# A change to a kernel

A Trainium2 kernel in Tile for eight cores. Each change is traced through the code before it is run; then its result is given, and at the end why.

## The inputs

From the reference program:

~~~python
kernel_name = 'mk_conv_preact_d2_conv_nchw32_r4_3a4aba'
~~~

The reference program's inputs, by name, type and shape, before any split over the cores:

~~~text
x: bfloat16 [8, 32, 128, 128]
L0_conv_weight: bfloat16 [32, 32, 3, 3]
L0_conv_bias: bfloat16 [32]
L1_conv_weight1: bfloat16 [32, 32, 36]
L1_conv_weight2: bfloat16 [32, 32, 36]
~~~

## The kernel

This version passes the check below.

~~~python
from contextlib import ExitStack
import numpy as np
from concourse import mybir
import concourse.bass as bass
from concourse.libnrt import PhysicalAddress, get_dma_mask_from_physical, logical_to_physical_core_id
A = mybir.AluOpType
AF = mybir.ActivationFunctionType
X = mybir.AxisListType.X
BF = mybir.dt.bfloat16
F32 = mybir.dt.float32
F16 = mybir.dt.float16
EPS = 1e-5
TAPS = [
    ((1, 1), [(0, 1.0)]),
    ((1, 2), [(15, 0.0317460335791111), (22, 0.9682539701461792)]),
    ((1, 0), [(18, 0.01587301678955555), (19, 0.01587301678955555), (25, 0.4841269850730896), (26, 0.4841269850730896)]),
    ((2, 1), [(16, 0.007936508394777775), (17, 0.02380952425301075), (23, 0.2420634925365448), (24, 0.726190447807312)]),
    ((0, 1), [(20, 0.02380952425301075), (21, 0.007936508394777775), (27, 0.726190447807312), (28, 0.2420634925365448)]),
]
def input_shard_spec():
    return {}
def _consts():
    k = np.arange(128)
    mg1 = (k[:, None] // 2 == k[None] // 2) / 16.0
    mg2 = ((k[:, None] % 32) // 2 == (k[None] % 32) // 2) / (64.0 * 512)
    mi2 = (k[:, None] % 32 == k[None] % 32) / (32.0 * 512)
    return np.concatenate([mg1, mg2, mi2], 1).astype(np.float32)
def kernel(tc, ins, outs):
    nc = tc.nc
    x, w0, b0, w1, w2 = (ins[k] for k in ("x", "L0_conv_weight", "L0_conv_bias", "L1_conv_weight1", "L1_conv_weight2"))
    o = outs[0]
    V, S, G, PE = nc.vector, nc.scalar, nc.gpsimd, nc.tensor
    ET = mybir.EngineType
    cn = nc.inline_tensor(_consts())
    with ExitStack() as es:
        sb = es.enter_context(tc.sbuf_pool(name="sb", bufs=1))
        tp = es.enter_context(tc.sbuf_pool(name="tp", bufs=1))
        t4 = es.enter_context(tc.sbuf_pool(name="t4", bufs=4))
        px = es.enter_context(tc.tile_pool(name="px", bufs=4, space=bass.MemoryType.PSUM))
        py = es.enter_context(tc.tile_pool(name="py", bufs=4, space=bass.MemoryType.PSUM))
        def T(shape, dt, name):
            return sb.tile(shape, dt, name=name)
        def bank(pool=None):
            return (pool or px).tile([128, 512], F32, name="px" if pool in (None, px) else "py")
        pid = nc.sync.partition_id()
        prev = (pid + 7) % 8
        nxt = (pid + 1) % 8
        es.enter_context(tc.manual_schedule(engines={ET.PE, ET.DVE, ET.Activation, ET.Pool, ET.SP}))
        al1 = T([128, 8, 2, 4], F32, "al1")
        alg = [T([128, 8, 4, 2], F32, f"alg{s}") for s in range(2)]
        ali = [T([128, 8, 4, 6], F32, f"ali{s}") for s in range(2)]
        alj = [T([128, 8, 4, 2], F32, f"alj{s}") for s in range(2)]
        rb = [T([128, 8, 4, 512], BF, f"rb{s}") for s in range(2)]
        ob = [T([128, 4, 512], BF, f"ob{s}") for s in range(2)]
        bufs = [al1[:]] + [t[:] for l in (alg, ali, alj, rb) for t in l]
        cc = es.enter_context(tc.collective(replica_groups=[list(range(8))], shared_outs=bufs, sems=35))
        sem = list(cc.sems)
        wn0 = T([32, 32, 9], BF, "wn0")
        wn = T([64, 32, 36], BF, "wn")
        bn = T([32, 1], BF, "bn")
        cst = T([128, 384], F32, "cst")
        S.dma_start(out=wn0[:], in_=w0.rearrange("o i a b -> o i (a b)"))
        S.dma_start(out=bn[:], in_=b0.rearrange("(o u) -> o u", u=1))
        S.dma_start(out=cst[:], in_=cn[:, :])
        mg1, mg2, mi2 = (cst[:, 128 * i:128 * i + 128] for i in range(3))
        xq = [T([128, 22, 128], BF, f"xq{s}") for s in range(2)]
        xr = [T([128, 4, 4, 128], BF, f"xr{s}") for s in range(2)]
        xvs = [x[4 * s:4 * s + 4].rearrange("b c h w -> (b c) h w") for s in range(2)]
        xps = [x[4 * s:4 * s + 4].rearrange("b c h w -> c b h w") for s in range(2)]
        for s in range(2):
            nc.sync.dma_start(out=xq[s][:, 3:19, :], in_=xvs[s][:, bass.ds(pid * 16, 16), :])
        for s in range(2):
            nc.sync.dma_start(out=xq[s][:, 0:3, :], in_=xvs[s][:, bass.ds(prev * 16 + 13, 3), :])
            nc.sync.dma_start(out=xq[s][:, 19:22, :], in_=xvs[s][:, bass.ds(nxt * 16, 3), :])
            if s == 0:
                nc.sync.dma_start(out=wn[0:32], in_=w1[:, :, :])
                nc.sync.dma_start(out=wn[32:64], in_=w2[:, :, :])
        for s in range(2):
            for q in range(4):
                nc.sync.dma_start(out=xr[s][32 * q:32 * q + 32], in_=xps[s][:, :, bass.ds(pid * 16 + 4 * q, 4), :])
        epsb = T([128, 1], F32, "epsb")
        G.memset(epsb[:], EPS)
        warm = T([128, 1], F32, "warm")
        S.activation(warm[:], epsb[:], AF.Abs_reciprocal_sqrt)
        ones = T([128, 128], F32, "ones")
        G.memset(ones[:], 1.0)
        ident = T([128, 128], F32, "ident")
        G.affine_select(out=ident[:], in_=ones[:], pattern=[[-1, 128]], base=0, channel_multiplier=1, compare_op=A.is_equal, fill=0.0)
        idb = T([128, 128], BF, "idb")
        G.tensor_copy(idb[:], ident[:])
        idh = T([32, 32], F16, "idh")
        G.tensor_copy(idh[:], ident[0:32, 0:32])
        sel = T([32, 4, 32], F32, "sel")
        G.tensor_copy(sel[:], ident[0:32, 0:32].unsqueeze(1).to_broadcast([32, 4, 32]))
        c1536 = T([128, 1], F32, "c1536")
        G.memset(c1536[:], 1536.0)
        zero = T([128, 64], F32, "zero")
        G.memset(zero[:], 0.0)
        Q = [T([128, 22, 130], F16, f"q{s}") for s in range(2)]
        Y = [T([128, 4, 8, 130], BF, f"y{s}") for s in range(2)]
        C1 = [T([128, 18, 130], BF, f"c1_{s}") for s in range(2)]
        RL = [T([128, 18, 130], BF, f"rl{s}") for s in range(2)]
        C2 = [T([128, 4, 512], BF, f"c2_{s}") for s in range(2)]
        for s in range(2):
            G.memset(Q[s][:, :, 0:130:129], 1536.0)
            G.memset(RL[s][:, :, 0:130:129], 0.0)
            G.memset(Y[s][:, :, 2:6, 0:130:129], 0.0)
        sw1 = T([32, 1], F32, "sw1")
        V.tensor_reduce(out=sw1[:], in_=wn0[:].rearrange("p a b -> p (a b)"), axis=X, op=A.max, apply_absolute_value=True)
        dsw = T([32, 32], F32, "dsw")
        V.tensor_scalar(out=dsw[:], in0=ident[0:32, 0:32], scalar1=sw1[:], scalar2=None, op0=A.mult)
        psw = bank()
        PE.matmul(psw[:, 0:32], ones[0:32, :], dsw[:], start=True, stop=True)
        swb = T([128, 1], F32, "swb")
        V.reduce_max(out=swb[:], in_=psw[:, 0:32], axis=X)
        isw = T([128, 1], F32, "isw")
        V.reciprocal(out=isw[:], in_=swb[:])
        MAG = 12582912.0
        qf = T([32, 9, 32], F32, "qf")
        qn = T([32, 10, 32], F16, "qn")
        V.tensor_scalar(out=isw[:], in0=isw[:], scalar1=127.0, scalar2=None, op0=A.mult)
        V.tensor_scalar(out=qf[:], in0=wn0[:].rearrange("p i t -> p t i"), scalar1=isw[0:32, :], scalar2=MAG, op0=A.mult, op1=A.add)
        V.tensor_scalar(out=qf[:], in0=qf[:], scalar1=-MAG, scalar2=127.0, op0=A.add, op1=A.min)
        V.tensor_scalar(out=qn[:, 0:9, :], in0=qf[:], scalar1=-127.0, scalar2=None, op0=A.max)
        qs = T([32, 32], F32, "qs")
        V.tensor_reduce(out=qs[:], in_=qn[:, 0:9, :].rearrange("p t i -> p i t"), axis=X, op=A.add)
        V.tensor_scalar(out=qn[:, 9, :], in0=qs[:], scalar1=-1.0, scalar2=None, op0=A.mult)
        off = T([128, 512], F16, "off")
        G.memset(off[:], 1536.0)
        bnf = T([32, 1], F32, "bnf")
        G.tensor_copy(bnf[:], bn[:])
        pbq = bank()
        PE.matmul(pbq[:, 0:1], sel[:].rearrange("p g c -> p (g c)"), bnf[:], start=True, stop=True)
        bcor = T([128, 1], F32, "bcor")
        S.activation(bcor[:], pbq[:, 0:1], AF.Identity)
        pid_g = nc.gpsimd.partition_id()
        mtab = T([128, 2, 8], F32, "mtab")
        G.memset(mtab[:], 1.0)
        G.memset(mtab[:, 0, 0:1], 0.0)
        G.memset(mtab[:, 1, 7:8], 0.0)
        mk = T([128, 2], F32, "mk")
        G.tensor_copy(mk[:], mtab[:, :, bass.ds(pid_g, 1)].rearrange("p a u -> p (a u)"))
        cmk = T([128, 2], F32, "cmk")
        G.tensor_scalar(out=cmk[:], in0=mk[:], scalar1=-1.0, scalar2=1.0, op0=A.mult, op1=A.add)
        bch = T([128, 2], F32, "bch")
        G.tensor_scalar(out=bch[:], in0=mk[:], scalar1=bcor[:], scalar2=0.0, op0=A.mult, op1=A.add)
        cmq = T([128, 2], F32, "cmq")
        G.tensor_scalar(out=cmq[:], in0=cmk[:], scalar1=1536.0, scalar2=None, op0=A.mult)
        st1 = T([128, 2, 4], F32, "st1")
        own = [xq[s][:, 3:19, :].rearrange("p h w -> p (h w)") for s in range(2)]
        for s in range(2):
            for k, op in ((2, A.max), (3, A.min)):
                jm = tp.tile([128, 2048], BF, name="jm")
                V.tensor_scalar(out=jm[:], in0=own[s], scalar1=1.0, scalar2=None, op0=A.mult, op1=op, accum_out=st1[:, s, k:k + 1])
        V.tensor_scalar(out=st1[:, :, 3], in0=st1[:, :, 3], scalar1=-1.0, scalar2=None, op0=A.mult)
        WL0 = T([128, 9, 32], F16, "WL0")
        WL9 = T([128, 4, 32], F16, "WL9")
        WL = [T([128, 5, 32], BF, f"WLd{i}") for i in range(2)]
        junk = T([128, 512], BF, "junk")
        G.memset(junk[:], 0.0)
        def warmup(p, n):
            for _ in range(n):
                PE.matmul(p[:], junk[:, 0:128], junk[:], start=True, stop=True)
        def spread(dst, src, row, e, taps, rep=None):
            p0 = bank()
            for t in range(taps + (rep is not None)):
                for g in range(4):
                    PE.matmul(p0[32 * g:32 * g + 32, 32 * t:32 * t + 32], src[row:row + 32, t, :], e, start=True, stop=True)
            S.activation(dst[:].rearrange("p t o -> p (t o)"), p0[:, 0:32 * taps], AF.Identity)
            if rep is not None:
                S.activation(rep[:], p0[:, 32 * taps:32 * taps + 32].unsqueeze(1).to_broadcast([128, 4, 32]), AF.Identity)
        pf = bank()
        for s in range(2):
            for j in range(16):
                PE.matmul(pf[:, 128 * s:128 * s + 128], own[s][:, 128 * j:128 * j + 128], idb[:], start=j == 0, stop=j == 15)
            jk = tp.tile([128, 2048], BF, name="jk")
            S.activation(jk[:], own[s], AF.Square, scale=float(1.0 / np.sqrt(2048.0)), accum_out=st1[:, s, 1:2])
        fs = T([128, 256], F32, "fs")
        S.activation(fs[:], pf[:, 0:256], AF.Identity, scale=1.0 / 2048)
        pm1 = bank()
        for s in range(2):
            PE.matmul(pm1[:, s:s + 1], fs[:, 128 * s:128 * s + 128], ones[:, 0:1], start=True, stop=True)
        S.activation(st1[:, :, 0], pm1[:, 0:2], AF.Identity)
        spread(WL0, qn, 0, idh[:], 9, WL9)
        def exch(al, st, k):
            cc.remote_dma_broadcast_einops(al, st, remote_sem=sem[k], repeat="R p f -> S p R f")
            cc.wait_inc(sem[k], 16, acquire=[al])
        def fl(ap):
            return ap.rearrange("p r a b -> p r (a b)")
        exch(fl(al1[:]), st1[:].rearrange("p s k -> p (s k)"), 0)
        xe = [T([128, 2, 2, 128], BF, f"xe{s}") for s in range(2)]
        ye = [T([128, 2, 2, 128], BF, f"ye{s}") for s in range(2)]
        def xbias(s):
            for i in range(4):
                v = xr[s][:, i]
                G.tensor_scalar(out=v, in0=v, scalar1=1.0, scalar2=bcor[:], op0=A.mult, op1=A.add)
        def xbias_edge(s):
            for e, j in ((0, 1), (1, 19)):
                G.tensor_scalar(out=xe[s][:, e], in0=xq[s][:, j:j + 2, :], scalar1=mk[:, e:e + 1], scalar2=bch[:, e:e + 1], op0=A.mult, op1=A.add)
        xbias(0)
        xbias_edge(0)
        acc = T([64, 5, 32], F32, "acc")
        kn = T([64, 5, 32], BF, "kn")
        for n in range(4):
            for t, (_, terms) in enumerate(TAPS):
                if n < len(terms):
                    k, c = terms[n]
                    dst = kn[:, t, :] if n == len(terms) - 1 else acc[:, t, :]
                    if n == 0:
                        V.tensor_scalar(out=dst, in0=wn[:, :, k], scalar1=c, scalar2=None, op0=A.mult)
                    else:
                        V.scalar_tensor_tensor(out=dst, in0=wn[:, :, k], scalar=c, in1=acc[:, t, :], op0=A.mult, op1=A.add)
        def moments(pref, mat, al, pool=None):
            n, k = al.shape[2], al.shape[3]
            pg = bank(pool)
            PE.matmul(pg[:, 0:8 * n * k], mat, al.rearrange("p r s k -> p (r s k)"), start=True, stop=True)
            mm = T([128, n, 2], F32, pref + "mm")
            V.tensor_reduce(out=mm[:], in_=pg[:, 0:8 * n * k].rearrange("p (r s k) -> p s k r", r=8, s=n)[:, :, 0:2, :], axis=X, op=A.add)
            nv = T([128, n], F32, pref + "nv")
            V.tensor_tensor(out=nv[:], in0=mm[:, :, 0], in1=mm[:, :, 0], op=A.mult)
            V.tensor_tensor(out=nv[:], in0=mm[:, :, 1], in1=nv[:], op=A.subtract)
            sd = T([128, n], F32, pref + "sd")
            S.activation(sd[:], nv[:], AF.Abs_reciprocal_sqrt, bias=epsb[:])
            return mm, sd
        def recip(pref, sd, n):
            return sd
        mx = T([128, 2, 2], F32, "mx")
        V.tensor_reduce(out=mx[:], in_=al1[:, :, :, 2:4].rearrange("p r s k -> p s k r"), axis=X, op=A.max)
        pw = bank(py)
        mm1, sd1 = moments("g1", mg1, al1[:])
        for i in range(2):
            spread(WL[i], kn, 32 * i, idb[32 * i:32 * i + 32, 32 * i:32 * i + 32], 5)
        warmup(pw, 4)
        mean = mm1[:, :, 0]
        va = T([128, 2], F32, "va")
        vb = T([128, 2], F32, "vb")
        nm = T([128, 2], F32, "nm")
        V.tensor_tensor(out=va[:], in0=mx[:, :, 0], in1=mean, op=A.subtract)
        V.tensor_tensor(out=vb[:], in0=mx[:, :, 1], in1=mean, op=A.add)
        V.tensor_scalar(out=nm[:], in0=mean, scalar1=-1.0, scalar2=None, op0=A.mult)
        V.tensor_tensor(out=va[:], in0=va[:], in1=vb[:], op=A.max)
        r1 = recip("g1", sd1, 2)
        vm = T([128, 1], F32, "vm")
        V.tensor_tensor(out=va[:], in0=va[:], in1=r1[:], op=A.mult)
        V.tensor_tensor(out=vm[:], in0=va[:, 0:1], in1=va[:, 1:2], op=A.max)
        dg = T([128, 128], F32, "dg")
        V.tensor_scalar(out=dg[:], in0=ident[:], scalar1=vm[:], scalar2=None, op0=A.mult)
        pd = bank()
        PE.matmul(pd[:, 0:128], ones[:], dg[:], start=True, stop=True)
        warmup(pw, 3)
        sx = T([128, 1], F32, "sx")
        V.reduce_max(out=sx[:], in_=pd[:, 0:128], axis=X)
        isx = T([128, 1], F32, "isx")
        V.reciprocal(out=isx[:], in_=sx[:])
        qa = T([128, 2], F32, "qa")
        V.tensor_scalar(out=qa[:], in0=r1[:], scalar1=isx[:], scalar2=127.0, op0=A.mult, op1=A.mult)
        qb = T([128, 2], F32, "qb")
        for s in range(2):
            V.scalar_tensor_tensor(out=qb[:, s:s + 1], in0=nm[:, s:s + 1], scalar=qa[:, s:s + 1], in1=c1536[:], op0=A.mult, op1=A.add)
        sc = T([128, 1], F32, "sc")
        V.tensor_scalar(out=sc[:], in0=sx[:], scalar1=swb[:], scalar2=1.0 / 16129.0, op0=A.mult, op1=A.mult)
        sch = T([128, 2], F32, "sch")
        G.tensor_scalar(out=sch[:], in0=mk[:], scalar1=sc[:], scalar2=0.0, op0=A.mult, op1=A.add)
        def quant(s, part):
            def p1(lo, hi, act):
                v, i = Q[s][:, lo:hi, 1:129], xq[s][:, lo:hi, :]
                if act:
                    S.activation(v, i, AF.Identity, scale=qa[:, s:s + 1], bias=qb[:, s:s + 1])
                else:
                    V.tensor_scalar(out=v, in0=i, scalar1=qa[:, s:s + 1], scalar2=qb[:, s:s + 1], op0=A.mult, op1=A.add)
            def p2(lo, hi):
                v = Q[s][:, lo:hi, 1:129]
                V.tensor_scalar(out=v, in0=v, scalar1=1663.0, scalar2=1409.0, op0=A.min, op1=A.max)
            def mask(lo, hi, e, eng=V):
                v = Q[s][:, lo:hi, 1:129]
                eng.tensor_scalar(out=v, in0=v, scalar1=mk[:, e:e + 1], scalar2=cmq[:, e:e + 1], op0=A.mult, op1=A.add)
            if part == 0:
                if s == 0:
                    p1(14, 20, True)
                    p1(2, 14, False)
                    p2(2, 14)
                    mask(2, 3, 0)
                    p2(14, 20)
                    mask(19, 20, 1)
                else:
                    p1(2, 20, True)
                    p1(0, 2, True)
                    p1(20, 22, True)
                    p2(2, 20)
            elif part == 1:
                if s == 0:
                    for lo in (0, 20):
                        p1(lo, lo + 2, True)
                else:
                    mask(2, 3, 0)
                    mask(19, 20, 1)
            else:
                for lo in (0, 20):
                    p2(lo, lo + 2)
                for lo, e in ((0, 0), (20, 1)):
                    mask(lo, lo + 2, e, G)
        stg = [T([128, 4, 2], F32, f"stg{s}") for s in range(2)]
        def c0_mm(s, pool, warm=0):
            p = [bank(pool) for _ in range(4)]
            warmup(p[0], warm)
            def taps(lo, hi):
                for n in range(lo, hi):
                    for i in range(4):
                        rows = slice(32 * i, 32 * i + 32)
                        if n == 0:
                            PE.matmul(p[i][:], WL9[rows].rearrange("p g o -> p (g o)"), off[rows, :], start=True, stop=False)
                            continue
                        t = n - 1
                        dy, dx = t // 3, t % 3
                        for q in range(4):
                            b = 4 * q + dy
                            PE.matmul(p[i][32 * q:32 * q + 32, :], WL0[rows, t, :], Q[s][rows, b + 2:b + 6, dx:dx + 128], start=False, stop=n == 9)
            return p, taps
        def c0_edge_mm(s, pool):
            p = bank(pool)
            for n in range(10):
                t = n - 1
                dy, dx = t // 3, t % 3
                for i in range(4):
                    rows = slice(32 * i, 32 * i + 32)
                    if n == 0:
                        PE.matmul(p[rows, :], WL9[rows, 0, :], off[rows, :], start=True, stop=False)
                    else:
                        rhs = Q[s][rows, dy:dy + 20, dx:dx + 128].rearrange("p (a b) w -> p a b w", b=2)[:, 0:10:9]
                        PE.matmul(p[rows, :], WL0[rows, t, :], rhs, start=False, stop=n == 9)
            return p
        def c0_own(s, p, i):
            yo = Y[s][:, i, 2:6, 1:129]
            V.scalar_tensor_tensor(out=yo, in0=p[i][:].rearrange("p (a w) -> p a w", w=128), scalar=sc[:], in1=xr[s][:, i],
                                   op0=A.mult, op1=A.add, accum_out=stg[s][:, i, 0:1])
            jk = t4.tile([128, 4, 128], BF, name="jk4")
            S.activation(jk[:], yo, AF.Square, accum_out=stg[s][:, i, 1:2])
        def c0_halo(s):
            y = Y[s][:].rearrange("p i a w -> p i (a w)")
            nc.sync.dma_start(out=y[32:128, :, 1:259], in_=y[0:96, :, 521:779])
            nc.sync.dma_start(out=y[0:96, :, 781:1039], in_=y[32:128, :, 261:519])
        def c0_exch(s):
            exch(fl(alg[s][:]), stg[s][:].rearrange("p a b -> p (a b)"), 1 + s)
        def c0_edge(s, p):
            for e in range(2):
                V.scalar_tensor_tensor(out=ye[s][:, e], in0=p[:, 256 * e:256 * e + 256].rearrange("p (a w) -> p a w", w=128), scalar=sch[:, e:e + 1], in1=xe[s][:, e], op0=A.mult, op1=A.add)
        def c0_edge_copy(s):
            for e in range(2):
                for i in range(4):
                    d, v = Y[s][96 * e:96 * e + 32, i, 6 * e:6 * e + 2, 1:129], ye[s][32 * i:32 * i + 32, e]
                    if i < 2:
                        G.tensor_copy(d, v)
                    else:
                        S.activation(d, v, AF.Identity)
        W1s = [T([128, 4, 5, 32], BF, f"W1_{s}") for s in range(2)]
        mob = [T([128, 4, 2], BF, f"mob{s}") for s in range(2)]
        def gn2(s):
            mm, sd = moments(f"g2{s}", mg2, alg[s][:], px if s else py)
            G.tensor_tensor(out=Y[s][:, :, :, 0:130:129], in0=zero[:].rearrange("p (i a b) -> p i a b", i=4, b=2),
                            in1=mm[:, :, 0:1].unsqueeze(3).to_broadcast([128, 4, 8, 2]), op=A.add)
            for e in range(2):
                G.tensor_scalar(out=mob[s][:, :, e], in0=mm[:, :, 0], scalar1=cmk[:, e:e + 1], scalar2=0.0, op0=A.mult, op1=A.add)
            r = recip(f"g2{s}", sd, 4)
            for i in range(4):
                V.tensor_scalar(out=W1s[s][:, i], in0=WL[0][:], scalar1=r[:, i:i + 1], scalar2=None, op0=A.mult)
        def c1_own(s, pool, warm=0):
            p = [bank(pool) for _ in range(4)]
            warmup(p[0], warm)
            for t, ((dy, dx), _) in enumerate(TAPS):
                for q in range(4):
                    rows = slice(32 * q, 32 * q + 32)
                    for i in range(4):
                        last = t == 4 and q in (1, 2)
                        PE.matmul(p[q][32 * i:32 * i + 32, :], W1s[s][rows, i, t, :], Y[s][rows, i, 1 + dy:5 + dy, dx:dx + 128], start=t == 0, stop=last)
            for i in range(4):
                for q, t, e, c in ((0, 4, 0, 0), (3, 3, 1, 384)):
                    rows = slice(32 * q, 32 * q + 32)
                    PE.matmul(p[q][32 * i:32 * i + 32, c:c + 128], W1s[s][rows, i, t, :], mob[s][rows, i, e:e + 1].to_broadcast([32, 128]), start=False, stop=True)
            return p
        bsi = [T([128, 4, 6], F32, f"bsi{s}") for s in range(2)]
        def c1_post(s, p):
            def rows(q):
                return C1[s][:, 1 + 4 * q:5 + 4 * q, 1:129]
            for q in (0, 2, 1, 3):
                if q == 1:
                    V.bn_stats(out=bsi[s][:, 1, :], in_=p[1][:])
                    V.bn_stats(out=bsi[s][:, 0, :], in_=rows(0))
                    V.bn_stats(out=bsi[s][:, 2, :], in_=rows(2))
                S.activation(rows(q), p[q][:].rearrange("p (a w) -> p a w", w=128), AF.Identity)
        def c1_post2(s):
            V.bn_stats(out=bsi[s][:, 3, :], in_=C1[s][:, 13:17, 1:129])
            exch(fl(ali[s][:]), bsi[s][:].rearrange("p a b -> p (a b)"), 3 + s)
        def c1_halo(s, pool):
            p = [bank(pool) for _ in range(2)]
            for t, ((dy, dx), _) in enumerate(TAPS):
                for e, q, b in ((0, 0, 0), (1, 3, 5)):
                    rows = slice(32 * q, 32 * q + 32)
                    for i in range(4):
                        PE.matmul(p[e][32 * i:32 * i + 32, 0:128], W1s[s][rows, i, t, :], Y[s][rows, i, b + dy, dx:dx + 128], start=t == 0, stop=t == 4)
            for e in range(2):
                S.activation(C1[s][:, 17 * e, 1:129], p[e][:, 0:128], AF.Identity, scale=mk[:, e:e + 1])
        W2a = [T([128, 5, 32], BF, f"W2a{s}") for s in range(2)]
        W2b = [T([128, 5, 32], BF, f"W2b{s}") for s in range(2)]
        moi = [T([128, 2], BF, f"moi{s}") for s in range(2)]
        def in1(s):
            mv = T([128, 2], F32, f"imv{s}")
            V.bn_aggr(out=mv[:], in_=ali[s][:].rearrange("p r a b -> p (r a b)"))
            m = mv[:, 0:1]
            sd = T([128, 1], F32, f"isd{s}")
            S.activation(sd[:], mv[:, 1:2], AF.Abs_reciprocal_sqrt, bias=epsb[:])
            V.tensor_scalar(out=RL[s][:, 1:17, 1:129], in0=C1[s][:, 1:17, 1:129], scalar1=m, scalar2=0.0, op0=A.subtract, op1=A.max)
            G.tensor_scalar(out=C1[s][:, :, 0:130:129], in0=zero[:, 0:36].rearrange("p (a b) -> p a b", b=2), scalar1=1.0, scalar2=m, op0=A.mult, op1=A.add)
            G.tensor_scalar(out=moi[s][:], in0=cmk[:], scalar1=m, scalar2=0.0, op0=A.mult, op1=A.add)
            nmk = T([128, 2], F32, f"nmk{s}")
            G.tensor_scalar(out=nmk[:], in0=mk[:], scalar1=m, scalar2=-1.0, op0=A.mult, op1=A.mult)
            r = sd
            V.tensor_scalar(out=W2a[s][:], in0=WL[1][:], scalar1=r[:], scalar2=0.2, op0=A.mult, op1=A.mult)
            V.tensor_scalar(out=W2b[s][:], in0=WL[1][:], scalar1=r[:], scalar2=0.8, op0=A.mult, op1=A.mult)
            for e in range(2):
                V.tensor_scalar(out=RL[s][:, 17 * e, 1:129], in0=C1[s][:, 17 * e, 1:129], scalar1=nmk[:, e:e + 1], scalar2=0.0, op0=A.add, op1=A.max)
        stj = [T([128, 4, 2], F32, f"stj{s}") for s in range(2)]
        def c2_mm(s, pool, gate=None, warm=0, fill=0):
            p = [bank(pool) for _ in range(4)]
            for _ in range(fill):
                PE.matmul(p[0][:, 0:16], junk[:, 0:128], junk[:, 0:16], start=True, stop=True)
            if gate is not None:
                PE.matmul(p[0][:], junk[:, 0:128], gate, start=True, stop=True)
            warmup(p[0], warm)
            def part(k):
                src, w = ((C1[s], W2a[s]), (RL[s], W2b[s]))[k]
                for t, ((dy, dx), _) in enumerate(TAPS):
                    for i in range(4):
                        rows = slice(32 * i, 32 * i + 32)
                        for q in range(4):
                            PE.matmul(p[i][32 * q:32 * q + 32, :], w[rows, t, :], src[rows, 4 * q + dy:4 * q + dy + 4, dx:dx + 128], start=k == 0 and t == 0, stop=k == 1 and t == 4)
                if k == 0:
                    for i in range(4):
                        rows = slice(32 * i, 32 * i + 32)
                        for q, t, e, c in ((0, 4, 0, 0), (3, 3, 1, 384)):
                            PE.matmul(p[i][32 * q:32 * q + 32, c:c + 128], W2a[s][rows, t, :], moi[s][rows, e:e + 1].to_broadcast([32, 128]), start=False, stop=False)
            return p, part
        def c2_post(s, p):
            def sq(i, v):
                jk = t4.tile([128, 512], BF, name="jk5")
                V.scalar_tensor_tensor(out=jk[:], in0=v, scalar=1.0, in1=v, op0=A.mult, op1=A.mult, accum_out=stj[s][:, i, 1:2])
            for i in range(4):
                S.activation(C2[s][:, i, :], p[i][:], AF.Identity, accum_out=stj[s][:, i, 0:1])
                if i < 3:
                    sq(i, C2[s][:, i, :])
                else:
                    jk = t4.tile([128, 512], BF, name="jk6")
                    S.activation(jk[:], C2[s][:, i, :], AF.Square, accum_out=stj[s][:, i, 1:2])
            exch(fl(alj[s][:]), stj[s][:].rearrange("p a b -> p (a b)"), 5 + s)
        def in2(s, pool):
            mm, r = moments(f"i2{s}", mi2, alj[s][:], pool)
            ab = T([128, 4, 4], F32, f"jab{s}")
            V.scalar_tensor_tensor(out=ab[:, 1, :], in0=mm[:, :, 0], scalar=-0.8, in1=r[:], op0=A.mult, op1=A.mult)
            V.tensor_scalar(out=ab[:, 0, :], in0=r[:], scalar1=0.8, scalar2=None, op0=A.mult)
            V.tensor_scalar(out=ab[:, 2, :], in0=r[:], scalar1=0.2, scalar2=None, op0=A.mult)
            V.tensor_scalar(out=ab[:, 3, :], in0=ab[:, 1, :], scalar1=0.25, scalar2=None, op0=A.mult)
            return ab
        def fin(s, ab, mid=None):
            zs = [t4.tile([128, 512], BF, name="c2n") for _ in range(4)]
            rs = [t4.tile([128, 512], BF, name="rl2") for _ in range(4)]
            for i in range(4):
                c = C2[s][:, i, :]
                S.activation(rs[i][:], c, AF.Relu, bias=ab[:, 1, i:i + 1], scale=ab[:, 0, i:i + 1])
                if i < 3:
                    (G if i == 2 else V).tensor_scalar(out=zs[i][:], in0=c, scalar1=ab[:, 2, i:i + 1], scalar2=ab[:, 3, i:i + 1], op0=A.mult, op1=A.add)
            def addy(i):
                v = zs[i][:].rearrange("p (a w) -> p a w", w=128)
                V.tensor_tensor(out=v, in0=v, in1=Y[s][:, i, 2:6, 1:129], op=A.add)
            def addr(i):
                V.tensor_tensor(out=ob[s][:, i, :], in0=zs[i][:], in1=rs[i][:], op=A.add)
            addy(0)
            addy(1)
            addr(0)
            addr(1)
            addy(2)
            if mid is not None:
                mid()
            S.activation(zs[3][:], C2[s][:, 3, :], AF.Identity, bias=ab[:, 3, 3:4], scale=ab[:, 2, 3:4])
            addr(2)
            addy(3)
            addr(3)
        def gather(s):
            ov = o[4 * s:4 * s + 4].rearrange("i c (r q a) w -> r q c i (a w)", r=8, q=4)
            def store(src, r):
                for q in range(4):
                    (S if s and q % 2 else nc.sync).dma_start(out=ov[r, q], in_=src[32 * q:32 * q + 32])
            def pieces(r):
                return ((0, 2), (2, 4)) if r in (1, 2, 4) else ((0, 4),)
            for arm in tc.SwitchCoreId([ET.Pool, ET.SP, ET.Activation] if s else [ET.Pool, ET.SP]):
                lg = arm.logical
                r = lg % 8
                base = lg - r
                dphys = logical_to_physical_core_id(base, arm.node_id_4, trn_type="TRN2")
                pa = PhysicalAddress.from_phys(dphys)
                mask = get_dma_mask_from_physical(arm.pa.phys, dphys)
                if r == 0:
                    store(ob[s][:], 0)
                    for q in (1, 2, 4, 5, 6, 7, 3):
                        sp = logical_to_physical_core_id(base + q, arm.node_id_4, trn_type="TRN2")
                        tot = bin(get_dma_mask_from_physical(sp, dphys)).count("1")
                        cc.wait_inc(sem[7 + 7 * s + q - 1], len(pieces(q)) * tot, acquire=[rb[s][:, q]])
                        store(rb[s][:, q], q)
                else:
                    for lo, hi in pieces(r):
                        cc.remote_dma(rb[s][:, r, lo:hi].rearrange("p a b -> p (a b)"), ob[s][:, lo:hi].rearrange("p a b -> p (a b)"),
                                      remote_sem=sem[7 + 7 * s + r - 1], pid=pa.pnc, routing_id=pa.rid, dma_engine_mask=mask, local_sem=sem[21 + 7 * s + r - 1])
                    if s == 1:
                        for z in range(2):
                            cc.wait_inc(sem[21 + 7 * z + r - 1], len(pieces(r)) * bin(mask).count("1"), acquire_for_writing=[ob[z][:]], block_collective=True)
        quant(0, 0)
        pa_, ta = c0_mm(0, px, warm=4)
        ta(0, 10)
        quant(0, 1)
        quant(0, 2)
        xbias(1)
        xbias_edge(1)
        pe0 = c0_edge_mm(0, py)
        quant(1, 0)
        for i in range(4):
            c0_own(0, pa_, i)
        c0_exch(0)
        c0_halo(0)
        quant(1, 1)
        c0_edge(0, pe0)
        c0_edge_copy(0)
        quant(1, 2)
        pb_, tb = c0_mm(1, px)
        tb(0, 6)
        gn2(0)
        tb(6, 10)
        pa1 = c1_own(0, py)
        for i in range(2):
            c0_own(1, pb_, i)
        c1_post(0, pa1)
        c1_post2(0)
        c1_halo(0, py)
        for i in range(2, 4):
            c0_own(1, pb_, i)
        c0_exch(1)
        c0_halo(1)
        pe1 = c0_edge_mm(1, px)
        in1(0)
        c0_edge(1, pe1)
        c0_edge_copy(1)
        pa2, tc2 = c2_mm(0, py, warm=3)
        tc2(0)
        gn2(1)
        tc2(1)
        pb1 = c1_own(1, px)
        c2_post(0, pa2)
        c1_post(1, pb1)
        fa = in2(0, py)
        c1_post2(1)
        c1_halo(1, px)
        fin(0, fa, lambda: in1(1))
        gather(0)
        pb2, tc2 = c2_mm(1, py, ob[0][:, 0], 4, 20)
        tc2(0)
        tc2(1)
        c2_post(1, pb2)
        fin(1, in2(1, px))
        gather(1)
~~~

## The check

Each version is built for the chip and then run in the instruction-level simulator with its race detector on. The run must end, and the outputs must be finite and agree with the reference within bounds. A version can fail by a data race, a semaphore race, a deadlock, NaN or inf, wrong values, a read of memory that it has not written, or a refusal by the build. The simulator fills memory that was never written with NaN and refuses most reads of bytes that still belong to an earlier tile. Tile gives a tile its slot at its first write; tiles of one tag take their slots in the order in which the code first writes them, while other ready work may be reordered; a deadlock over slots is found when the kernel is built. The race detector takes semaphore waits and drains, with what follows from them, as order. Queue order serves between TensorE's matmuls and transposes, except in the row-tile case below; on another engine it does not order a compute instruction's write after an earlier compute instruction's read, whatever the distance. It also counts as data races, when nothing orders them, two engines on one PSUM bank and 32-partition quadrant, reads included; two matmuls from different row tiles of one tiling mode into one bank and quadrant; and two Pool instructions in which different Q7 cores both read or both write the same 16 partitions, the cores being counted from each operand's start partition. A wait on an engine's compute instruction covers its earlier compute instructions. Most reads of SBUF or PSUM bytes last written under another tensor's name are refused, padding included.

## Change 1, to the kernel above

~~~diff
--- before.py
+++ after.py
@@ -61,14 +61,15 @@
         cst = T([128, 384], F32, "cst")
         S.dma_start(out=wn0[:], in_=w0.rearrange("o i a b -> o i (a b)"))
         S.dma_start(out=bn[:], in_=b0.rearrange("(o u) -> o u", u=1))
-        S.dma_start(out=cst[:], in_=cn[:, :])
         mg1, mg2, mi2 = (cst[:, 128 * i:128 * i + 128] for i in range(3))
         xq = [T([128, 22, 128], BF, f"xq{s}") for s in range(2)]
         xr = [T([128, 4, 4, 128], BF, f"xr{s}") for s in range(2)]
         xvs = [x[4 * s:4 * s + 4].rearrange("b c h w -> (b c) h w") for s in range(2)]
         xps = [x[4 * s:4 * s + 4].rearrange("b c h w -> c b h w") for s in range(2)]
         for s in range(2):
-            nc.sync.dma_start(out=xq[s][:, 3:19, :], in_=xvs[s][:, bass.ds(pid * 16, 16), :])
+            for h in (0, 8):
+                nc.sync.dma_start(out=xq[s][:, 3 + h:11 + h, :], in_=xvs[s][:, bass.ds(pid * 16 + h, 8), :])
+        nc.sync.dma_start(out=cst[:], in_=cn[:, :])
         for s in range(2):
             nc.sync.dma_start(out=xq[s][:, 0:3, :], in_=xvs[s][:, bass.ds(prev * 16 + 13, 3), :])
             nc.sync.dma_start(out=xq[s][:, 19:22, :], in_=xvs[s][:, bass.ds(nxt * 16, 3), :])
@@ -118,13 +119,12 @@
         MAG = 12582912.0
         qf = T([32, 9, 32], F32, "qf")
         qn = T([32, 10, 32], F16, "qn")
-        V.tensor_scalar(out=isw[:], in0=isw[:], scalar1=127.0, scalar2=None, op0=A.mult)
-        V.tensor_scalar(out=qf[:], in0=wn0[:].rearrange("p i t -> p t i"), scalar1=isw[0:32, :], scalar2=MAG, op0=A.mult, op1=A.add)
-        V.tensor_scalar(out=qf[:], in0=qf[:], scalar1=-MAG, scalar2=127.0, op0=A.add, op1=A.min)
-        V.tensor_scalar(out=qn[:, 0:9, :], in0=qf[:], scalar1=-127.0, scalar2=None, op0=A.max)
+        isq = T([32, 1], F32, "isq")
+        G.tensor_scalar(out=isq[:], in0=isw[0:32, :], scalar1=127.0, scalar2=0.0, op0=A.mult, op1=A.add)
+        G.tensor_scalar(out=qf[:], in0=wn0[:].rearrange("p i t -> p t i"), scalar1=isq[:], scalar2=MAG, op0=A.mult, op1=A.add)
+        G.tensor_scalar(out=qf[:], in0=qf[:], scalar1=-MAG, scalar2=127.0, op0=A.add, op1=A.min)
+        G.tensor_scalar(out=qn[:, 0:9, :], in0=qf[:], scalar1=-127.0, scalar2=0.0, op0=A.max, op1=A.add)
         qs = T([32, 32], F32, "qs")
-        V.tensor_reduce(out=qs[:], in_=qn[:, 0:9, :].rearrange("p t i -> p i t"), axis=X, op=A.add)
-        V.tensor_scalar(out=qn[:, 9, :], in0=qs[:], scalar1=-1.0, scalar2=None, op0=A.mult)
         off = T([128, 512], F16, "off")
         G.memset(off[:], 1536.0)
         bnf = T([32, 1], F32, "bnf")
@@ -147,12 +147,13 @@
         cmq = T([128, 2], F32, "cmq")
         G.tensor_scalar(out=cmq[:], in0=cmk[:], scalar1=1536.0, scalar2=None, op0=A.mult)
         st1 = T([128, 2, 4], F32, "st1")
+        sth = T([128, 2, 3], F32, "sth")
         own = [xq[s][:, 3:19, :].rearrange("p h w -> p (h w)") for s in range(2)]
-        for s in range(2):
-            for k, op in ((2, A.max), (3, A.min)):
+        chunks = [(own[0][:, 0:1024], sth[:, 0, :]), (own[0][:, 1024:2048], sth[:, 1, :]), (own[1], st1[:, 1, 1:4])]
+        for v, d in chunks:
+            for k, sg in ((1, 1.0), (2, -1.0)):
                 jm = tp.tile([128, 2048], BF, name="jm")
-                V.tensor_scalar(out=jm[:], in0=own[s], scalar1=1.0, scalar2=None, op0=A.mult, op1=op, accum_out=st1[:, s, k:k + 1])
-        V.tensor_scalar(out=st1[:, :, 3], in0=st1[:, :, 3], scalar1=-1.0, scalar2=None, op0=A.mult)
+                V.tensor_scalar(out=jm[:, 0:v.shape[1]], in0=v, scalar1=sg, scalar2=None, op0=A.mult, op1=A.max, accum_out=d[:, k:k + 1])
         WL0 = T([128, 9, 32], F16, "WL0")
         WL9 = T([128, 4, 32], F16, "WL9")
         WL = [T([128, 5, 32], BF, f"WLd{i}") for i in range(2)]
@@ -170,24 +171,27 @@
             if rep is not None:
                 S.activation(rep[:], p0[:, 32 * taps:32 * taps + 32].unsqueeze(1).to_broadcast([128, 4, 32]), AF.Identity)
         pf = bank()
-        for s in range(2):
-            for j in range(16):
-                PE.matmul(pf[:, 128 * s:128 * s + 128], own[s][:, 128 * j:128 * j + 128], idb[:], start=j == 0, stop=j == 15)
+        for n, (v, d) in enumerate(chunks):
             jk = tp.tile([128, 2048], BF, name="jk")
-            S.activation(jk[:], own[s], AF.Square, scale=float(1.0 / np.sqrt(2048.0)), accum_out=st1[:, s, 1:2])
-        fs = T([128, 256], F32, "fs")
-        S.activation(fs[:], pf[:, 0:256], AF.Identity, scale=1.0 / 2048)
-        pm1 = bank()
-        for s in range(2):
-            PE.matmul(pm1[:, s:s + 1], fs[:, 128 * s:128 * s + 128], ones[:, 0:1], start=True, stop=True)
-        S.activation(st1[:, :, 0], pm1[:, 0:2], AF.Identity)
-        spread(WL0, qn, 0, idh[:], 9, WL9)
+            S.activation(jk[:, 0:v.shape[1]], v, AF.Square, scale=float(1.0 / np.sqrt(2048.0)), accum_out=d[:, 0:1])
+            m = n // 2
+            for j in range(v.shape[1] // 128):
+                PE.matmul(pf[:, 128 * m:128 * m + 128], idb[:], v[:, 128 * j:128 * j + 128], start=n != 1 and j == 0, stop=n != 0 and j == v.shape[1] // 128 - 1)
+            if n > 0:
+                fs = tp.tile([128, 128], F32, name="fs")
+                S.activation(fs[:], pf[:, 128 * m:128 * m + 128], AF.Identity, scale=1.0 / 2048, accum_out=st1[:, m, 0:1])
+        G.tensor_tensor(out=st1[:, 0, 1:2], in0=sth[:, 0, 0:1], in1=sth[:, 1, 0:1], op=A.add)
+        for k in (1, 2):
+            G.tensor_scalar(out=st1[:, 0, k + 1:k + 2], in0=sth[:, 0, k:k + 1], scalar1=sth[:, 1, k:k + 1], scalar2=0.0, op0=A.max, op1=A.add)
         def exch(al, st, k):
             cc.remote_dma_broadcast_einops(al, st, remote_sem=sem[k], repeat="R p f -> S p R f")
             cc.wait_inc(sem[k], 16, acquire=[al])
         def fl(ap):
             return ap.rearrange("p r a b -> p r (a b)")
         exch(fl(al1[:]), st1[:].rearrange("p s k -> p (s k)"), 0)
+        V.tensor_reduce(out=qs[:], in_=qn[:, 0:9, :].rearrange("p t i -> p i t"), axis=X, op=A.add)
+        V.tensor_scalar(out=qn[:, 9, :], in0=qs[:], scalar1=-1.0, scalar2=None, op0=A.mult)
+        spread(WL0, qn, 0, idh[:], 9, WL9)
         xe = [T([128, 2, 2, 128], BF, f"xe{s}") for s in range(2)]
         ye = [T([128, 2, 2, 128], BF, f"ye{s}") for s in range(2)]
         def xbias(s):
@@ -199,17 +203,6 @@
                 G.tensor_scalar(out=xe[s][:, e], in0=xq[s][:, j:j + 2, :], scalar1=mk[:, e:e + 1], scalar2=bch[:, e:e + 1], op0=A.mult, op1=A.add)
         xbias(0)
         xbias_edge(0)
-        acc = T([64, 5, 32], F32, "acc")
-        kn = T([64, 5, 32], BF, "kn")
-        for n in range(4):
-            for t, (_, terms) in enumerate(TAPS):
-                if n < len(terms):
-                    k, c = terms[n]
-                    dst = kn[:, t, :] if n == len(terms) - 1 else acc[:, t, :]
-                    if n == 0:
-                        V.tensor_scalar(out=dst, in0=wn[:, :, k], scalar1=c, scalar2=None, op0=A.mult)
-                    else:
-                        V.scalar_tensor_tensor(out=dst, in0=wn[:, :, k], scalar=c, in1=acc[:, t, :], op0=A.mult, op1=A.add)
         def moments(pref, mat, al, pool=None):
             n, k = al.shape[2], al.shape[3]
             pg = bank(pool)
@@ -217,10 +210,14 @@
             mm = T([128, n, 2], F32, pref + "mm")
             V.tensor_reduce(out=mm[:], in_=pg[:, 0:8 * n * k].rearrange("p (r s k) -> p s k r", r=8, s=n)[:, :, 0:2, :], axis=X, op=A.add)
             nv = T([128, n], F32, pref + "nv")
-            V.tensor_tensor(out=nv[:], in0=mm[:, :, 0], in1=mm[:, :, 0], op=A.mult)
-            V.tensor_tensor(out=nv[:], in0=mm[:, :, 1], in1=nv[:], op=A.subtract)
+            if n <= 2:
+                for i in range(n):
+                    V.scalar_tensor_tensor(out=nv[:, i:i + 1], in0=mm[:, i, 0:1], scalar=mm[:, i, 0:1], in1=mm[:, i, 1:2], op0=A.mult, op1=A.subtract)
+            else:
+                V.tensor_tensor(out=nv[:], in0=mm[:, :, 0], in1=mm[:, :, 0], op=A.mult)
+                V.tensor_tensor(out=nv[:], in0=nv[:], in1=mm[:, :, 1], op=A.subtract)
             sd = T([128, n], F32, pref + "sd")
-            S.activation(sd[:], nv[:], AF.Abs_reciprocal_sqrt, bias=epsb[:])
+            S.activation(sd[:], nv[:], AF.Abs_reciprocal_sqrt, bias=epsb[:], scale=-1.0)
             return mm, sd
         def recip(pref, sd, n):
             return sd
@@ -228,8 +225,6 @@
         V.tensor_reduce(out=mx[:], in_=al1[:, :, :, 2:4].rearrange("p r s k -> p s k r"), axis=X, op=A.max)
         pw = bank(py)
         mm1, sd1 = moments("g1", mg1, al1[:])
-        for i in range(2):
-            spread(WL[i], kn, 32 * i, idb[32 * i:32 * i + 32, 32 * i:32 * i + 32], 5)
         warmup(pw, 4)
         mean = mm1[:, :, 0]
         va = T([128, 2], F32, "va")
@@ -243,10 +238,8 @@
         vm = T([128, 1], F32, "vm")
         V.tensor_tensor(out=va[:], in0=va[:], in1=r1[:], op=A.mult)
         V.tensor_tensor(out=vm[:], in0=va[:, 0:1], in1=va[:, 1:2], op=A.max)
-        dg = T([128, 128], F32, "dg")
-        V.tensor_scalar(out=dg[:], in0=ident[:], scalar1=vm[:], scalar2=None, op0=A.mult)
         pd = bank()
-        PE.matmul(pd[:, 0:128], ones[:], dg[:], start=True, stop=True)
+        PE.matmul(pd[:, 0:128], vm[:].to_broadcast([128, 128]), ident[:], start=True, stop=True)
         warmup(pw, 3)
         sx = T([128, 1], F32, "sx")
         V.reduce_max(out=sx[:], in_=pd[:, 0:128], axis=X)
@@ -255,12 +248,11 @@
         qa = T([128, 2], F32, "qa")
         V.tensor_scalar(out=qa[:], in0=r1[:], scalar1=isx[:], scalar2=127.0, op0=A.mult, op1=A.mult)
         qb = T([128, 2], F32, "qb")
-        for s in range(2):
+        sc = T([128, 1], F32, "sc")
+        def qbias(s):
             V.scalar_tensor_tensor(out=qb[:, s:s + 1], in0=nm[:, s:s + 1], scalar=qa[:, s:s + 1], in1=c1536[:], op0=A.mult, op1=A.add)
-        sc = T([128, 1], F32, "sc")
-        V.tensor_scalar(out=sc[:], in0=sx[:], scalar1=swb[:], scalar2=1.0 / 16129.0, op0=A.mult, op1=A.mult)
+        qbias(0)
         sch = T([128, 2], F32, "sch")
-        G.tensor_scalar(out=sch[:], in0=mk[:], scalar1=sc[:], scalar2=0.0, op0=A.mult, op1=A.add)
         def quant(s, part):
             def p1(lo, hi, act):
                 v, i = Q[s][:, lo:hi, 1:129], xq[s][:, lo:hi, :]
@@ -279,9 +271,12 @@
                     p1(14, 20, True)
                     p1(2, 14, False)
                     p2(2, 14)
+                    p2(14, 20)
                     mask(2, 3, 0)
-                    p2(14, 20)
                     mask(19, 20, 1)
+                    qbias(1)
+                    V.tensor_scalar(out=sc[:], in0=sx[:], scalar1=swb[:], scalar2=1.0 / 16129.0, op0=A.mult, op1=A.mult)
+                    G.tensor_scalar(out=sch[:], in0=mk[:], scalar1=sc[:], scalar2=0.0, op0=A.mult, op1=A.add)
                 else:
                     p1(2, 20, True)
                     p1(0, 2, True)
@@ -299,6 +294,21 @@
                     p2(lo, lo + 2)
                 for lo, e in ((0, 0), (20, 1)):
                     mask(lo, lo + 2, e, G)
+        acc = T([64, 5, 32], F32, "acc")
+        kn = T([64, 5, 32], BF, "kn")
+        def disco():
+            for n in range(4):
+                for t, (_, terms) in enumerate(TAPS):
+                    if n < len(terms):
+                        k, c = terms[n]
+                        dst = kn[:, t, :] if n == len(terms) - 1 else acc[:, t, :]
+                        if n == 0:
+                            V.tensor_scalar(out=dst, in0=wn[:, :, k], scalar1=c, scalar2=None, op0=A.mult)
+                        else:
+                            V.scalar_tensor_tensor(out=dst, in0=wn[:, :, k], scalar=c, in1=acc[:, t, :], op0=A.mult, op1=A.add)
+        def disco_spread():
+            for i in range(2):
+                spread(WL[i], kn, 32 * i, idb[32 * i:32 * i + 32, 32 * i:32 * i + 32], 5)
         stg = [T([128, 4, 2], F32, f"stg{s}") for s in range(2)]
         def c0_mm(s, pool, warm=0):
             p = [bank(pool) for _ in range(4)]
@@ -310,7 +320,7 @@
                         if n == 0:
                             PE.matmul(p[i][:], WL9[rows].rearrange("p g o -> p (g o)"), off[rows, :], start=True, stop=False)
                             continue
-                        t = n - 1
+                        t = (3, 4, 5, 0, 1, 2, 6, 7, 8)[n - 1]
                         dy, dx = t // 3, t % 3
                         for q in range(4):
                             b = 4 * q + dy
@@ -515,10 +525,12 @@
         pa_, ta = c0_mm(0, px, warm=4)
         ta(0, 10)
         quant(0, 1)
+        disco()
         quant(0, 2)
         xbias(1)
         xbias_edge(1)
         pe0 = c0_edge_mm(0, py)
+        disco_spread()
         quant(1, 0)
         for i in range(4):
             c0_own(0, pa_, i)
~~~

### Trace

1. The diff, in order:
   - The `cst` load moves from the Activation queue to SP. Each `xq` load becomes two loads of 8 rows.
   - The weight quantisation moves from V to G, with a new `isq`. The `qs` and `qn[:, 9]` lines move below the first `exch`.
   - The statistics of shard 0 are taken in halves through a new `sth`. The minimum becomes a maximum of the negated input.
   - The `pf` matmuls swap operands, `fs` becomes a `tp` tile, `pm1` goes, and G combines the halves into `st1`.
   - `spread(WL0…)` moves below `exch`.
   - The `acc`/`kn` loop becomes `disco()`, and the two `WL` spreads become `disco_spread()`. Both are called later.
   - `nv` changes sign, with `scale=-1.0` in the activation.
   - `dg` goes, and `vm` is broadcast as the stationary operand.
   - `qbias(1)`, `sc` and `sch` move into `quant(0, 0)`, and two of its lines swap.
   - The taps of `c0_mm` are permuted.

2. Loads. For h=0 the destination is rows 3:11 from `pid*16`. For h=8 it is rows 11:19 from `pid*16+8`. Together they cover 3:19, as before. `cst` is still written whole before `mg1` is read by a matmul, and the dependency is on the tile. This closes.

3. Quantisation on G. `isq = isw*127 + 0` reads `isw[0:32]`, which V's reciprocal writes. `isw` has no other reader. `qf` gets x·isq+MAG, then −MAG and min 127, then max −127 into `qn[:, 0:9]`. All operands are SBUF and start at partition 0, so each 16-partition group stays with one core. The Trainium skill's GPSIMD page says that program order does not make Pool's cores wait for each other where partitions cross. Here they do not cross. `qn[:, 9]` is written by V before `spread(WL0…)` reads it.

4. Is every `st1` element written before `exch`? The chunks give `d = sth[:, 0]`, `sth[:, 1]` and `st1[:, 1, 1:4]`.
   - V writes d[1] = max x and d[2] = max(−x). ACT writes d[0].
   - For n=2 that fills st1[1,1], [1,2] and [1,3].
   - G fills st1[0,1] by a sum, and [0,2] and [0,3] by max for k=1,2.
   - `fs` with `accum_out` fills st1[0,0] at n=1 and st1[1,0] at n=2.

   All eight are written. Each half's square is scaled by 1/2048, so their sum is the full mean square.

5. `pf` accumulation. m = n//2 gives 0, 0, 1. n=0 starts at j=0 and does not stop. n=1 does not start and stops at j=7. n=2 starts and stops over 16 chunks, in columns 128:256. The start at n=2 clears the bits of the whole bank, but the group in columns 0:128 is already complete and only its bits are lost.

   With identity stationary, out[p,w] sums the chunks, and the free-axis accumulation with 1/2048 gives the mean. Can ACT's read of columns 0:128 meet the PE writes of n=2 in the same bank? Both touch the one tile `pf`, and Tile's bank-level tracking serialises two engines within a tensor. No race follows.

6. Variance and maximum. `nv` = mean² − E, and `scale=-1.0` with bias eps gives var + eps. The n=4 branch subtracts in the same direction. For `pd`, out[i,j] = Σk vm[k]·ident[k,j] = vm[j], as with `dg`. These agree with the old values.

7. The permuted taps (3,4,5,0,1,2,6,7,8): the last, n=9, is t=8 and stops. n=0 still starts the bank through `WL9`. Each t appears once. `qbias(1)` is written before `quant(1, 0)` reads `qb[:, 1:2]`. `sch` is written before `c0_edge(0)`.

8. The moved spreads. `spread` takes `p0 = bank()`, and `bank(None)` is pool `px`, tag "px", `bufs=4`. The px tiles by first write are now:
   - psw slot 0, pbq slot 1, pf slot 2, p0 of WL0 slot 3;
   - pg of g1 and pd, which reuse freed slots;
   - the four tiles of `c0_mm(0, px, warm=4)`.

   `pw` and `pe0` are in py. All four `pa_` tiles are written in `ta(0, 10)`, so they hold all four px banks. Their only reader is `c0_own(0, pa_, i)`.

9. Call order: `ta(0, 10)`, `quant(0, 1)`, `disco()`, `quant(0, 2)`, `xbias(1)`, `xbias_edge(1)`, `c0_edge_mm(0, py)`, `disco_spread()`, `quant(1, 0)`, then `c0_own(0, pa_, i)`. Can the first `p0` of `disco_spread` get a bank? It is the next px tile, and a px slot is freed only after the last accessor of a `pa_` tile. That is V's `scalar_tensor_tensor` in `c0_own`, written later.

10. A later release alone need not block, since V could run ahead of PE. The queues, kept in code order under `manual_schedule(engines={PE, DVE, Activation, Pool, SP})`:
   - PE: the `p0` matmuls of WL[0] wait for the release of `pa_[0]` by V.
   - ACT: `S.activation(dst…)` of that spread reads `p0`, so it waits for PE. Behind it stand the three `p1` activations of `quant(1, 0)`, with `p1(2, 20, True)` first.
   - V: `p2(2, 20)` of `quant(1, 0)` rewrites `Q[1][:, 2:20]`, so it waits for that `p1` on ACT. Behind it stands `c0_own(0, pa_, 0)`.

   So PE waits for V's `c0_own`, V's `p2` waits for ACT's `p1`, ACT's `p1` stands behind the WL[0] copy, and that copy waits for PE. The cycle is closed.

11. Could free reordering break it? Only if ACT or V passed its own earlier instruction. The Trainium skill's PSUM page calls the ScalarE and VectorE queues strict FIFO, and the manual schedule names both engines, so issue order is the code's. The old code ran these spreads before `c0_mm`, when the px slots had already-traced readers. `disco()` itself only reads `wn` and writes `kn` on V, and adds no wait on px.

12. Weighing: the arithmetic, the new tiles and the shared `pf` bank close. The moved `disco_spread()` asks for a fifth px bank while four live tiles hold the pool, and their readers lie behind work that waits for that spread. This depends on no timing. The forecast is a deadlock over the px slots, to be found when the kernel is built. The remaining doubt is how strictly the manual schedule fixes the order.

Verdict before the run: it deadlocks (chance of passing: 6 in 100).

### Result

The version deadlocked.

~~~text
concourse.bass_interp.DeadlockException: Deadlock detected!
Tile px_646 (needed by I-647, InstMatmult from kernel.py::169) is waiting for a slot of tag 'px' (without tag= or offset=, a tile's tag is its name) of pool 'px' (bufs=4); all of that tag's slots are held by px_422, px_423, px_424, px_425.
If the tiles on a line above must be live at the same time, raise bufs= for their tag or give some of them another tag.
Core 0, ins I-648, InstMatmult from kernel.py::169 deadlocked waiting for instruction I-647, InstMatmult from kernel.py::169 to start in instruction I-648
Core 0, ins I-649, InstMatmult from kernel.py::169 deadlocked waiting for instruction I-648, InstMatmult from kernel.py::169 to start in instruction I-649
Core 0, ins I-651, InstMatmult from kernel.py::169 deadlocked waiting for instruction I-649, InstMatmult from kernels/tile_own_4
~~~

## Trying a fix

Steps 8 to 10 found this fault. px_646, needed by I-647 at kernel.py::169, is the p0 of disco_spread, and px_422 to px_425 are the four pa_ tiles. The message is cut in its last line. A repair can give the spreads a bank outside px.

~~~diff
--- before.py
+++ after.py
@@ -163,6 +163,6 @@
             for _ in range(n):
                 PE.matmul(p[:], junk[:, 0:128], junk[:], start=True, stop=True)
-        def spread(dst, src, row, e, taps, rep=None):
-            p0 = bank()
+        def spread(dst, src, row, e, taps, rep=None, pool=None):
+            p0 = bank(pool)
             for t in range(taps + (rep is not None)):
                 for g in range(4):
@@ -309,5 +309,5 @@
         def disco_spread():
             for i in range(2):
-                spread(WL[i], kn, 32 * i, idb[32 * i:32 * i + 32, 32 * i:32 * i + 32], 5)
+                spread(WL[i], kn, 32 * i, idb[32 * i:32 * i + 32, 32 * i:32 * i + 32], 5, pool=py)
         stg = [T([128, 4, 2], F32, f"stg{s}") for s in range(2)]
         def c0_mm(s, pool, warm=0):
~~~

In py only pw and pe0 precede the two p0 tiles, so four slots suffice without a wait on c0_own. The next py users, gn2(0) and c1_own(0, py), wait for the last warm-up, the WL copies and c0_edge, all written earlier. PSUM stays at eight banks. The risk is a second fault elsewhere in this large change, hidden because the deadlock stopped the run; the trace's other checks make that less likely. Chance of passing: 87 in 100.

The patched version passed the check.

The run confirms that the spreads build and pass with `p0` in `py`; the patched version was not run on a chip. The patch cures the fault, and every hunk of change 1 stays. It gives up some slack in `py`: `gn2(0)` and `c1_own(0, py)` now share its four slots with the two spreads. Moving the call of `disco_spread()` below the `c0_own(0, pa_, i)` loop is another place to mend, which no run tested.

## Why change 1 failed

The deciding rule is that a tag holds at most `bufs` live tiles, and that a slot whose release lies behind work waiting for that slot never comes free. The count is in the code: `bufs=4` for `px`, and four tiles in `pa_`. The chain through the queues is read from the code; the message as printed names only the waiting tile with its tag and pool, the four tiles that hold the slots, and the stalled matmuls. Before the change the same spreads ran ahead of `c0_mm(0, px, warm=4)`, when no `pa_` tile was held.

On a chip. The build stops while the instructions are being ordered, so no program exists and nothing reaches a chip.

The trace in hindsight. The forecast of a deadlock was right, and steps 8 to 10 decided it. Step 11 is false in "only reads `wn` and writes `kn` on V": `disco()` also writes and reads `acc`, though it still adds no wait on `px`. Step 1 is false in "Each `xq` load becomes two loads of 8 rows": only the 3:19 loads split; the 0:3 and 19:22 loads stay as they were. The result answers the doubt in step 12: the order that the build used did not let `c0_own` pass. The pass of the patched version fits the weighing that the rest of the change closes.

To carry over. When a helper that takes a tile from a pool is moved between the writes of a set of tiles and their readers, count the live tiles of its tag against `bufs`, then check whether the readers are queued behind the helper's own results.
